# A change to a kernel

A Trainium2 kernel in raw Bass for eight cores. Each change is traced through the code before it is run; then its result is given, and at the end why.

## The inputs

The reference program's inputs, by name, type and shape, before any split over the cores:

~~~text
L0_attn_hidden_states: float32 [4, 256, 512]
L0_attn_q_codes: int32 [512, 4096]
L0_attn_q_scales: float32 [4, 4096]
L0_attn_k_codes: int32 [512, 1024]
L0_attn_k_scales: float32 [4, 1024]
L0_attn_v_codes: int32 [512, 1024]
L0_attn_v_scales: float32 [4, 1024]
L0_attn_o_codes: int32 [4096, 512]
L0_attn_o_scales: float32 [32, 512]
L0_ffn_W_gate: float16 [1792, 512]
L0_ffn_W_up: float16 [1792, 512]
L0_ffn_W_down: float16 [512, 1792]
~~~

## The kernel

This version passes the check below. Parts that the changes do not touch are left out, as marked.

~~~python
from contextlib import ExitStack
import concourse.bass as bass
from concourse import mybir
F32 = mybir.dt.float32
F32R = mybir.dt.float32r
F16 = mybir.dt.float16
I32 = mybir.dt.int32
ALU = mybir.AluOpType
ACT = mybir.ActivationFunctionType
CORES = 8
P = 128
BATCH, SEQ, HID = 4, 256, 512
OWN = BATCH * SEQ // CORES
EARLY = OWN // 2
TILES = SEQ // P
KT = HID // P
NH, NKV = 32, 8
HPG = NH // NKV
GROUPS = NKV
UNITS = 2 + HPG
ROWS = TILES + HPG
ADDED = KT - 1
PAIRS = HPG // 2
PW = P + SEQ
BLOCKS = [slice(0, P), slice(P, PW)]
LAST = GROUPS - 1
SCALED = [(g, 2) for g in range(LAST - 1)] + [(LAST - 1, 0), (LAST - 1, 1), (LAST - 1, 2), (LAST, 1)]
SUMMED = len(SCALED) - 1
VECTOR_HEADS = [(g, h) for g in range(LAST - 2) for h in (0, 1, 3)] + [
    (LAST - 2, 0), (LAST - 2, 3), (LAST - 2, 1), (LAST - 1, 3), (LAST, 0), (LAST, 2), (LAST, 3)]
VECTOR_NORMALISED = [0, LAST - 1, LAST]
TINY = 1e-30
M_DONE = 8
FFN = 1792
MT = FFN // P
CHUNK_TILES = [range(m, m + 2) for m in range(0, MT - 2, 2)] + [range(m, m + 1) for m in (MT - 2, MT - 1)]
CHUNKS = len(CHUNK_TILES)
CHW = 2 * OWN
HALF = HID // 2
DOWN_LOADS = [[slice(2 * c, 2 * c + 2) for c in part] for part in (range(4), range(4, 7))]
DOWN_LAG = 1
SCALE = P ** -0.5
EPS = 1e-5
CLOCK_START, CLOCK_FIRST, CLOCK_NORM, CLOCK_HALVES = 6, 4, 6, 1
OFFSET = -8.0
MASKED = 3.0e38
HIGHEST = 3.4e38
RING = 2
CODES = 3
V_RING = 3
K_BANK = [0, 1]
Q_BANK = [3, 4, 3, 2]
V_BANK = 2
OUT_BANK = [2, 0, 1, 4]
DRAIN_OUT_BANK = [[4, 0, 1, 4], [4, 0, 1, 2], [4, 0, 1]]
LAST_SCORE_BANK = [3, 2]
ROPE_COLS = [slice(0, 4 * P), slice(4 * P, 6 * P)]
ROPE_LAST = [1, 3]
def f(ap):
    return ap.bitcast(F32)
def layer_kernel(nc, x, x_own, kc, vc, vs, qc, us, oc, os_, vs_all, wg, wu, wd, rope_k, rope_q, causal, eye, out):
    with ExitStack() as whole:
        def sem(name):
            return whole.enter_context(nc.semaphore(name))
        def sb(name, shape, dt):
            return whole.enter_context(nc.sbuf_tensor(name, shape, dt))
        def tiles3(ap):
            return ap.rearrange("p (k c) -> p k c", k=KT)
        def ring(name, n, shape, dt):
            return [sb(f"{name}{i}", shape, dt) for i in range(n)]
        ps_u = [whole.enter_context(nc.psum_tensor(f"ps_u{i}", [P, 512], F32)) for i in range(5)]
        ps_s = [whole.enter_context(nc.psum_tensor(f"ps_s{i}", [P, 512], F32)) for i in range(2)]
        ps_pv = whole.enter_context(nc.psum_tensor("ps_pv", [P, 512], F32))
        xn2_banks = [ps_s[0], ps_u[4]]
        y_banks = [ps_pv, ps_s[1]]
        sum_banks = [*ps_s, ps_u[2], ps_u[3]]
        ident = sb("ident", [P, P], F32)
        cos_sb = sb("cos_sb", [P, ROWS * P], F32)
        sin_sb = sb("sin_sb", [P, ROWS * P], F32)
        rope_q_sb = sb("rope_q_sb", [P, 2, OWN], F32)
        mask = sb("mask", [P, PW], F32)
        unit_scale = sb("unit_scale", [P, GROUPS, 1 + HPG, KT], F32)
        out_scale = sb("out_scale", [P, KT, NH], F32)
        out_scale_m = sb("out_scale_m", [P, KT, NH], F32)
        v_scale_all = sb("v_scale_all", [P, NKV * P * KT // P], F32)
        v_most = sb("v_most", [P, 1], F32)
# ... lines 87 to 90 left out
        most = sb("most", [P, 1], F32)
        most_some = sb("most_some", [P, 1], F32)
        most_inv = sb("most_inv", [P, 1], F32)
        x_all = sb("x_all", [P, TILES, HID], F32)
        xn_32 = sb("xn_32", [P, KT, SEQ], F32)
        xn_hi = sb("xn_hi", [P, KT, SEQ], F16)
        xn_lo = sb("xn_lo", [P, KT, SEQ], F16)
        bn = sb("bn", [P, TILES + 1, 6], F32)
        mv = sb("mv", [P, TILES + 1, 2], F32)
        ln = sb("ln", [P, 6, TILES + 1], F32)
        k_codes = ring("k_codes", CODES, [P, KT, P], I32)
        v_codes = ring("v_codes", CODES, [P, KT * P], I32)
        v_scale = ring("v_scale", CODES, [P, KT * P], F32)
        q_codes = sb("q_codes", [P, CODES, HPG, KT, P], I32)
        o_codes = ring("o_codes", RING, [P, HPG, HID], I32)
        wk = ring("wk", RING, [P, KT, P], F16)
        wq = ring("wq", RING, [P, HPG, KT, P], F16)
        wv = ring("wv", RING, [P, KT, P], F32)
        wo = ring("wo", RING, [P, HPG, HID], F16)
        raw = ring("raw", RING, [P, ROWS * P], F32)
        swapped = ring("swapped", RING, [P, ROWS * P], F32)
        roped = ring("roped", RING, [P, ROWS * P], F32)
        v_sb = ring("v_sb", V_RING, [P, TILES, P], F32)
        prob = ring("prob", RING, [P, PAIRS, PW], F32)
        least = sb("least", [P, RING, PAIRS, 2], F32)
        rsum = sb("rsum", [P, RING, PAIRS, 2], F32)
        rinv = sb("rinv", [P, RING, PAIRS, 2], F32)
        prob_t = ring("prob_t", RING, [P, PAIRS, PW], F32)
        heads_hi = ring("heads_hi", RING, [P, PAIRS, TILES, 2, EARLY], F16)
        heads_lo = ring("heads_lo", RING, [P, PAIRS, TILES, 2, EARLY], F16)
        out_t = sb("out_t", [P, KT, OWN], F32)
        out_t_pool = sb("out_t_pool", [P, KT * OWN], F32)
        x_res = x_all[:, 0, :]
        out_scaled = [tiles3(x_all[:, 1, :]), sb("out_scaled1", [P, KT, OWN], F32)]
        gate_16 = q_codes[:].rearrange("p r h k d -> p (r h k d)").bitcast(F16)[:, 0:MT * KT * P].rearrange(
            "p (m k c) -> p m k c", m=MT, k=KT)
        up_16 = sb("up_16", [P, MT, KT, P], F16)
        down_16 = sb("down_16", [P, MT, HID], F16)
        down_32 = sb("down_32", [P, MT, HID], F32R)
        xn2_hi, xn2_lo = xn_hi[:, :, 0:OWN], xn_lo[:, :, 0:OWN]
        h_hi = ring("h_hi", 2, [P, CHW], F32R)
        h_lo = ring("h_lo", 2, [P, CHW], F32R)
        row_bufs = [swapped[t][:, 0:HID] for t in range(TILES)]
        x2, row2, y_sb = x_res, raw[0][:, 0:HID], raw[1][:, 0:HID]
        silu_bufs = [swapped[i][:, 0:CHW] for i in range(2)]
        hidden_bufs = [roped[i][:, 0:CHW] for i in range(2)]
        last_scaled = tiles3(raw[(LAST - 1) % RING][:, 0:HID])
        eps_sb = sb("eps_sb", [P, 1], F32)
        table_probe = sb("table_probe", [P, 4], F32)
        d_x = [sem(f"d_x{t}") for t in range(TILES)]
        d_own, d_id, d_mask, d_us = sem("d_own"), sem("d_id"), sem("d_mask"), sem("d_us")
        d_tab, d_tab_q, tab_q = sem("d_tab"), sem("d_tab_q"), sem("tab_q")
        d_k, d_v = ([sem(f"d_{n}{i}") for i in range(CODES)] for n in "kv")
        d_q = [[sem(f"d_q{i}_{j}") for j in range(PAIRS)] for i in range(CODES)]
        d_o = [sem(f"d_o{i}") for i in range(RING)]
        d_swap = [[sem(f"d_swap{i}_{p}") for p in range(2)] for i in range(RING)]
        d_os, d_vs = sem("d_os"), sem("d_vs")
        d_gate, d_up, d_down, d_out = sem("d_gate"), sem("d_up"), sem("d_down"), sem("d_out")
        ln_bn, ln_mv, ln_chain, ln_row, ln_t = sem("ln_bn"), sem("ln_mv"), sem("ln_chain"), sem("ln_row"), sem("ln_t")
        ln_root, eps_set = sem("ln_root"), sem("eps_set")
        ln_32, ln_hi, ln_lo = sem("ln_32"), sem("ln_hi"), sem("ln_lo")
        k_cast, q_cast, wv_prod, o_cast, o_cast_last, o_cast_v, down_cast = (
            sem(n) for n in ("k_cast", "q_cast", "wv_prod", "o_cast", "o_cast_last", "o_cast_v", "down_cast"))
        m_chain, m_ones, m_mm = sem("m_chain"), sem("m_ones"), sem("m_mm")
        u_mm, u_first, u_acc, v_mm, v_out = sem("u_mm"), sem("u_first"), sem("u_acc"), sem("v_mm"), sem("v_out")
        r_cos, r_sin, r_out = sem("r_cos"), sem("r_sin"), sem("r_out")
        s_mm, s_least, s_exp, s_inv, s_nrm, s_nrm_v = (
            sem(n) for n in ("s_mm", "s_least", "s_exp", "s_inv", "s_nrm", "s_nrm_v"))
        t_mm, t_copy, pv_mm, pv_hi, pv_lo = sem("t_mm"), sem("t_copy"), sem("pv_mm"), sem("pv_hi"), sem("pv_lo")
        o_mm, o_zero, o_acc, o_scaled, o_sum, o_t = (
            sem(n) for n in ("o_mm", "o_zero", "o_acc", "o_scaled", "o_sum", "o_t"))
        f_x2, f_gate, f_up, f_silu, f_h, f_hi, f_lo, f_down, f_y_mm, f_y = (
            sem(n) for n in ("f_x2", "f_gate", "f_up", "f_silu", "f_h", "f_hi", "f_lo", "f_down", "f_y_mm", "f_y"))
        def loaded(g, dmas, slots=CODES):
            return 16 * dmas * (g // slots + 1)
        def of_unit(g, u):
            return UNITS * g + u + 1
        def of_first(g, h=None):
            return (1 + HPG) * g + (1 if h is None else h + 2)
        def of_k(g, k):
            return (1 + HPG) * ADDED * g + k
        def of_q(g, h, k=ADDED):
            return of_k(g, ADDED) + 2 * ADDED * (h // 2) + 2 * (k - 1) + h % 2 + 1
        def of_head(g, h):
            return HPG * g + h + 1
        def of_pair(g, j):
            return 2 * g + j + 1
        def of_block(g, j, b):
            return 2 * PAIRS * g + 2 * j + b + 1
        def of_out(g, h, c=KT - 1):
            return KT * VECTOR_HEADS.index((g, h)) + c + 1
        def out_bank(g, h):
            if (g, h) == (LAST, HPG - 1):
                return ps_pv
            return ps_u[(OUT_BANK if active(g + 3) else DRAIN_OUT_BANK[g - LAST + 2])[h]]
        def score_bank(g, j):
            return ps_s[j] if g < GROUPS - 1 else ps_u[LAST_SCORE_BANK[j]]
        def ucols(u):
            return slice(u * P, (u + 1) * P)
        def of_head_rows(row, h):
            pairs = row[:, TILES * P:].rearrange("p (j t s c) -> p j t s c", j=PAIRS, t=TILES, s=2)
            return pairs[:, h // 2, :, h % 2, :]
        def k_term(k):
            return ps_u[K_BANK[k // 2]][:, (k % 2) * SEQ:(k % 2 + 1) * SEQ]
        def kcols(k):
            return slice(k * P, (k + 1) * P)
        def halves_of(ap):
            return ap.rearrange("p (t c) -> p t c", t=TILES)
        def active(g):
            return 0 <= g < GROUPS
        with nc.Block() as block:
            @block.sync
            def _(sp):
                def load_k(g):
                    n = g % CODES
                    if g >= CODES:
                        sp.wait_ge(k_cast, g - CODES + 1)
                    sp.dma_start(k_codes[n][:], kc[g]).then_inc(d_k[n], 16)
                def load_v(g):
                    n = g % CODES
                    if g >= CODES:
                        sp.wait_ge(wv_prod, g - CODES + 1)
                    sp.dma_start(v_codes[n][:], vc[g]).then_inc(d_v[n], 16)
                    sp.dma_start(v_scale[n][:], vs[g].partition_broadcast(P)).then_inc(d_v[n], 16)
                def load_q(g, j):
                    n, pair = g % CODES, slice(2 * j, 2 * j + 2)
                    if g >= CODES:
                        sp.wait_ge(q_cast, of_pair(g - CODES, j))
                    sp.dma_start(q_codes[:, n, pair], qc[g][:, pair]).then_inc(d_q[n][j], 16)
                def load_o(g):
                    n = g % RING
                    if g >= RING:
                        sp.wait_ge(o_cast, of_pair(g - RING, PAIRS - 1))
                    sp.dma_start(o_codes[n][:], oc[g]).then_inc(d_o[n], 16)
                def load_down(part):
                    for c in DOWN_LOADS[part]:
                        sp.dma_start(down_16[:, c], wd[:, c]).then_inc(d_down, 16)
                def swap_halves(g, p):
                    n, c = g % RING, ROPE_COLS[p]
                    sp.wait_ge(u_acc, of_q(g, ROPE_LAST[p]))
                    if g >= RING:
                        sp.wait_ge(r_out, of_pair(g - RING, p))
                    sp.dma_start(swapped[n][0:64, c], raw[n][64:128, c]).then_inc(d_swap[n][p], 16)
                    sp.dma_start(swapped[n][64:128, c], raw[n][0:64, c]).then_inc(d_swap[n][p], 16)
                for t in range(TILES):
                    sp.dma_start(x_all[:, t, :], x[t]).then_inc(d_x[t], 16)
                sp.dma_start(ident[:], eye).then_inc(d_id, 16)
                sp.dma_start(v_scale_all[:], vs_all).then_inc(d_vs, 16)
                sp.dma_start(unit_scale[:], us).then_inc(d_us, 16)
                load_k(0)
                load_q(0, 0)
                load_q(0, 1)
                load_v(0)
                sp.dma_start(rope_q_sb[:], rope_q).then_inc(d_tab_q, 16)
                for n, table in enumerate((cos_sb, sin_sb)):
                    sp.dma_start(table[:, 0:SEQ], rope_k[n]).then_inc(d_tab, 16)
                load_k(1)
                sp.dma_start(out_scale[:], os_).then_inc(d_os, 16)
                load_q(1, 0)
                load_q(1, 1)
                load_k(2)
                sp.dma_start(mask[:], causal).then_inc(d_mask, 16)
                for i in range(GROUPS):
                    swap_halves(i, 0)
                    if active(i + 1):
# ... lines 256 to 274 left out
                sp.dma_start(x_res, x_own).then_inc(d_own, 16)
                sp.wait_ge(q_cast, of_pair(GROUPS - 1, PAIRS - 1))
                sp.dma_start(gate_16, wg).then_inc(d_gate, 16)
                sp.dma_start(up_16[:], wu).then_inc(d_up, 16)
                for i in range(2):
                    half = slice(i * HALF, (i + 1) * HALF)
                    sp.wait_ge(f_y, i + 1)
                    sp.dma_start(out[:, half], y_sb[:, half]).then_inc(d_out, 16)
                sp.wait_ge(d_out, 32)
            @block.scalar
            def _(act):
                def copy(out, in_):
                    return act.activation(out, in_, ACT.Copy)
                def tables_of_queries():
                    act.wait_ge(d_tab_q, 16)
                    for n, table in enumerate((cos_sb, sin_sb)):
                        one = halves_of(rope_q_sb[:, n]).unsqueeze(2).broadcast_to([P, TILES, 2, EARLY])
                        for j in range(PAIRS):
                            pair = table[:, (TILES + 2 * j) * P:(TILES + 2 * j + 2) * P]
                            copy(pair.rearrange("p (t s c) -> p t s c", t=TILES, s=2), one).then_inc(tab_q, 1)
                def cast_q(g, j):
                    pair = slice(2 * j, 2 * j + 2)
                    act.wait_ge(d_q[g % CODES][j], loaded(g, 1))
                    if g == 1:
                        act.wait_ge(q_cast, PAIRS)
                    if g >= RING:
                        act.wait_ge(u_mm, of_unit(g - RING, 2 + 2 * j + 1))
                    act.activation(wq[g % RING][:, pair], q_codes[:, g % CODES, pair], ACT.Copy, bias=OFFSET).then_inc(q_cast, 1)
                def cast_o(g, j):
                    n, pair = g % RING, slice(2 * j, 2 * j + 2)
                    if j == 0:
                        act.wait_ge(d_o[n], loaded(g, 1, RING))
                    if g >= RING:
                        act.wait_ge(o_mm, of_head(g - RING, 2 * j + 1))
                    act.activation(wo[n][:, pair], o_codes[n][:, pair], ACT.Copy, bias=OFFSET).then_inc(o_cast, 1)
                def raw_free(g, p):
                    if g >= RING:
                        act.wait_ge(d_swap[g % RING][p], loaded(g - RING, 2, RING))
                        act.wait_ge(r_cos, of_pair(g - RING, p))
                def first_k(g):
                    if g == 0:
                        act.wait_ge(d_us, 16)
                    act.wait_ge(u_mm, of_unit(g, 0))
                    raw_free(g, 0)
                    act.activation(raw[g % RING][:, 0:SEQ], k_term(0), ACT.Copy, scale=unit_scale[:, g, 0, 0:1]).then_inc(u_first, 1)
                def first_q(g, h):
                    act.wait_ge(u_mm, of_unit(g, 2 + h))
                    raw_free(g, h // 2)
                    act.activation(of_head_rows(raw[g % RING], h), halves_of(ps_u[Q_BANK[h]][:, kcols(0)]), ACT.Copy,
                                   scale=unit_scale[:, g, 1 + h, 0:1]).then_inc(u_first, 1)
                def v_to_sbuf(g):
                    act.wait_ge(v_mm, g + 1)
                    if g >= V_RING:
                        act.wait_ge(pv_mm, g - V_RING + 1)
                    copy(v_sb[g % V_RING][:].rearrange("p t d -> p (t d)"), ps_u[V_BANK][:, 0:TILES * P]).then_inc(v_out, 1)
                def exps(g, j):
                    n = g % RING
                    act.wait_ge(s_least, of_block(g, j, 1))
                    for b in range(2):
                        p = prob[n][:, j, BLOCKS[b]]
                        act.activation(p, p, ACT.Exp, bias=least[:, n, j, b:b + 1], scale=-1.0,
                                       accum_out=rsum[:, n, j, b:b + 1]).then_inc(s_exp, 1)
                def prob_t_to_sbuf(g, j):
                    act.wait_ge(t_mm, of_pair(g, j))
                    if g >= RING:
                        act.wait_ge(pv_mm, g - RING + 1)
                    copy(prob_t[g % RING][:, j, :], ps_s[j][:, 0:PW]).then_inc(t_copy, 1)
                def heads_to_sbuf(g):
                    act.wait_ge(pv_mm, g + 1)
                    if g == 0:
                        act.wait_ge(m_chain, M_DONE)
                    if g >= RING:
                        act.wait_ge(o_mm, of_head(g - RING, HPG - 1))
                    act.activation(heads_hi[g % RING][:].rearrange("p j t s c -> p (j t s c)"), ps_pv[:], ACT.Copy,
                                   scale=most_inv[:]).then_inc(pv_hi, 1)
                def scale_output(n):
                    g, h = SCALED[n]
                    to = out_scaled[n % RING] if n < SUMMED else last_scaled
                    act.wait_ge(o_mm, of_head(g, h))
                    if RING <= n < SUMMED:
                        act.wait_ge(o_sum, n - RING + 1)
                    for c in range(KT):
                        act.activation(to[:, c, :], out_bank(g, h)[:, kcols(c)], ACT.Copy,
                                       scale=out_scale_m[:, c, HPG * g + h:HPG * g + h + 1]).then_inc(o_scaled, 1)
                def normed_hi(t):
                    act.wait_ge(ln_t, t + 1)
                    copy(xn_hi[:, :, ucols(t)], tiles3(ps_s[t][:])).then_inc(ln_hi, 1)
                def root(first, tiles):
                    act.wait_ge(ln_mv, first + tiles)
                    own = slice(first, first + tiles)
                    act.activation(ln[:, 0, own], mv[:, own, 1], ACT.Sqrt, bias=eps_sb[:]).then_inc(ln_root, 1)
                act.wait_ge(eps_set, 1)
                act.activation(table_probe[:, 0:1], eps_sb[:], ACT.Sqrt)
                root(0, TILES)
                act.activation(table_probe[:, 1:2], eps_sb[:], ACT.Exp)
                for t in range(TILES):
                    normed_hi(t)
                for t in range(TILES):
                    act.wait_ge(ln_lo, t + 1)
                    copy(xn_32[:, :, ucols(t)], tiles3(ps_s[t][:])).then_inc(ln_32, 1)
                first_k(0)
                for i in range(GROUPS):
                    g, b, s, o = i, i - 1, i - 2, i - 3
                    first_q(g, 0)
                    first_q(g, 1)
                    if i == 0:
                        tables_of_queries()
                    if i == 2:
                        cast_q(g, 1)
                    if active(o):
                        cast_o(o, 1)
                    if active(s):
                        prob_t_to_sbuf(s, 0)
                    if active(g + 1) and i > 2:
                        cast_q(g + 1, 0)
                    if active(s):
                        prob_t_to_sbuf(s, 1)
                    if s == 0:
                        cast_q(g + 1, 0)
                        heads_to_sbuf(s)
# ... lines 395 to 431 left out
                for i in range(2):
                    act.wait_ge(ln_t, TILES + i + 1)
                    copy(xn2_hi[:, 2 * i:2 * i + 2], halves_of(xn2_banks[i][:, 0:HALF])).then_inc(ln_hi, 1)
                for c, tiles in enumerate(CHUNK_TILES):
                    cols = slice(0, len(tiles) * OWN)
                    act.wait_ge(f_gate, c + 1)
                    if c >= 2:
                        act.wait_ge(f_h, c - 1)
                    act.activation(silu_bufs[c % 2][:, cols], ps_u[c % 2][:, cols], ACT.Silu).then_inc(f_silu, 1)
                    act.wait_ge(f_h, c + 1)
                    if c >= 2:
                        act.wait_ge(f_down, c - 1)
                    copy(h_hi[c % 2][:, cols], hidden_bufs[c % 2][:, cols]).then_inc(f_hi, 1)
            @block.vector
            def _(dve):
# ... lines 447 to 461 left out
                def statistics(first, rows):
                    for t, row in enumerate(rows, first):
                        if first == 0:
                            dve.wait_ge(d_x[t], 16)
                        dve.bn_stats(bn[:, t, :], row).then_inc(ln_bn, 1)
                    for t in range(first, first + len(rows)):
                        dve.wait_ge(ln_bn, t + 1)
                        dve.bn_aggr(mv[:, t, :], bn[:, t, :]).then_inc(ln_mv, 1)
                def normalise(t, rows, to):
                    dve.tensor_scalar(to, rows, mv[:, t, 0:1], ln[:, 5, t:t + 1], ALU.subtract, ALU.mult).then_inc(ln_row, 1)
                def product(out, codes, scale):
                    return dve.scalar_tensor_tensor(out=out, in0=codes, scalar=OFFSET, in1=scale, op0=ALU.add, op1=ALU.mult)
                def v_weights(g):
                    n = g % CODES
                    dve.wait_ge(d_v[n], loaded(g, 2))
                    if g >= RING:
                        dve.wait_ge(v_mm, g - RING + 1)
                    product(wv[g % RING][:].rearrange("p k d -> p (k d)"), v_codes[n][:], v_scale[n][:]).then_inc(wv_prod, 1)
                def add_output(g, h):
                    dve.wait_ge(o_mm, of_head(g, h))
                    for c in range(KT):
                        if g == 0 and h == 0:
                            dve.wait_ge(o_zero, 2)
                        else:
                            dve.wait_ge(o_acc, of_out(g, h, c) - KT)
                        dve.scalar_tensor_tensor(
                            out=out_t[:, c, :], in0=out_bank(g, h)[:, kcols(c)],
                            scalar=out_scale_m[:, c, HPG * g + h:HPG * g + h + 1], in1=out_t[:, c, :],
                            op0=ALU.mult, op1=ALU.add).then_inc(o_acc, 1)
                def cast_last_o():
                    n, pair = LAST % RING, slice(2, 4)
                    dve.wait_ge(d_o[n], loaded(LAST, 1, RING))
                    dve.wait_ge(o_mm, of_head(LAST - RING, 3))
                    dve.tensor_scalar(wo[n][:, pair], o_codes[n][:, pair], OFFSET, None, ALU.add).then_inc(o_cast_v, 1)
                def heads_rest(g):
                    n = g % RING
                    dve.wait_ge(pv_hi, g + 1)
                    hi, lo = (b[n][:].rearrange("p j t s c -> p (j t s c)") for b in (heads_hi, heads_lo))
                    dve.scalar_tensor_tensor(out=lo, in0=ps_pv[:], scalar=most_inv[:], in1=hi,
                                             op0=ALU.mult, op1=ALU.subtract).then_inc(pv_lo, 1)
                def largest_v_scale():
                    dve.wait_ge(d_vs, 16)
                    dve.tensor_reduce(v_most[:], v_scale_all[:], op=ALU.max, axis=mybir.AxisListType.X).then_inc(m_chain, 1)
                    dve.tensor_reduce(v_least[:], v_scale_all[:], op=ALU.min, axis=mybir.AxisListType.X).then_inc(m_chain, 1)
                    dve.wait_ge(m_chain, 2)
                    dve.scalar_tensor_tensor(out=v_size[:], in0=v_least[:], scalar=-1.0, in1=v_most[:],
                                             op0=ALU.mult, op1=ALU.max).then_inc(m_chain, 1)
                    dve.wait_ge(m_chain, 3)
                    dve.tensor_scalar(v_diag[:], ident[:], v_size[:], None, ALU.mult).then_inc(m_chain, 1)
                def largest_v_scale_inverse():
                    dve.wait_ge(m_mm, 1)
                    dve.tensor_reduce(most[:], ps_pv[:, 0:P], op=ALU.max, axis=mybir.AxisListType.X).then_inc(m_chain, 1)
                    dve.wait_ge(m_chain, 5)
                    dve.tensor_scalar(most_some[:], most[:], TINY, None, ALU.max).then_inc(m_chain, 1)
                    dve.wait_ge(m_chain, 6)
                    dve.reciprocal(most_inv[:], most_some[:]).then_inc(m_chain, 1)
                    dve.wait_ge(d_os, 16)
                    dve.tensor_scalar(out_scale_m[:], out_scale[:], most_some[:], None, ALU.mult).then_inc(m_chain, 1)
                    dve.wait_ge(m_chain, M_DONE)
                def other_term_k(g, k):
                    row = raw[g % RING][:, 0:SEQ]
                    if k == 1:
                        dve.wait_ge(u_first, of_first(g))
                    else:
                        dve.wait_ge(u_mm, of_unit(g, 1))
                        dve.wait_ge(u_acc, of_k(g, k - 1))
                    dve.scalar_tensor_tensor(out=row, in0=k_term(k), scalar=unit_scale[:, g, 0, k:k + 1], in1=row,
                                             op0=ALU.mult, op1=ALU.add).then_inc(u_acc, 1)
                def other_terms_q(g, j):
                    for k in range(1, KT):
                        for h in (2 * j, 2 * j + 1):
                            if k == 1:
                                dve.wait_ge(u_first, of_first(g, h))
                            else:
                                dve.wait_ge(u_acc, of_q(g, h, k - 1))
                            row = of_head_rows(raw[g % RING], h)
                            dve.scalar_tensor_tensor(
                                out=row, in0=halves_of(ps_u[Q_BANK[h]][:, kcols(k)]), scalar=unit_scale[:, g, 1 + h, k:k + 1],
                                in1=row, op0=ALU.mult, op1=ALU.add).then_inc(u_acc, 1)
                def maxima(g, j):
                    n = g % RING
                    if g == 0:
                        dve.wait_ge(d_mask, 16)
                    if g >= RING:
                        dve.wait_ge(t_mm, of_pair(g - RING, j))
                    dve.wait_ge(s_mm, of_pair(g, j))
                    for b, cols in enumerate(BLOCKS):
                        dve.tensor_tensor_reduce(
                            out=prob[n][:, j, cols], in0=score_bank(g, j)[:, cols], in1=mask[:, cols],
                            scale=1.0, scalar=HIGHEST, op0=ALU.add, op1=ALU.min,
                            accum_out=least[:, n, j, b:b + 1]).then_inc(s_least, 1)
                def inverse_sums(g):
                    n = g % RING
                    dve.wait_ge(s_exp, of_block(g, PAIRS - 1, 1))
                    dve.reciprocal(rinv[:, n], rsum[:, n]).then_inc(s_inv, 1)
                def normalise_probs(g):
                    n = g % RING
                    dve.wait_ge(s_inv, g + 1)
                    for j in range(PAIRS):
                        for b, cols in enumerate(BLOCKS):
                            dve.tensor_scalar(prob[n][:, j, cols], prob[n][:, j, cols], rinv[:, n, j, b:b + 1], None,
                                              ALU.mult).then_inc(s_nrm_v, 1)
# ... lines 564 to 655 left out
            def _(pool):
                def cast_k(g):
                    pool.wait_ge(d_k[g % CODES], loaded(g, 1))
                    if g >= RING:
                        pool.wait_ge(u_mm, of_unit(g - RING, 1))
                    pool.tensor_scalar(wk[g % RING][:], k_codes[g % CODES][:], OFFSET, 1.0, ALU.add, ALU.mult).then_inc(k_cast, 1)
                def rope_cos_part(g, p):
                    n, c = g % RING, ROPE_COLS[p]
                    pool.wait_ge(u_acc, of_q(g, ROPE_LAST[p]))
                    if g >= RING:
                        pool.wait_ge(s_mm, of_pair(g - RING, 1))
                    pool.tensor_tensor(roped[n][:, c], raw[n][:, c], cos_sb[:, c], ALU.mult).then_inc(r_cos, 1)
                def rope_sin_part(g, p):
                    n, c = g % RING, ROPE_COLS[p]
                    pool.wait_ge(d_swap[n][p], loaded(g, 2, RING))
                    pool.tensor_tensor(swapped[n][:, c], swapped[n][:, c], sin_sb[:, c], ALU.mult).then_inc(r_sin, 1)
                    pool.wait_ge(r_cos, of_pair(g, p))
                    pool.wait_ge(r_sin, of_pair(g, p))
                    pool.tensor_tensor(roped[n][:, c], roped[n][:, c], swapped[n][:, c], ALU.add).then_inc(r_out, 1)
                def normalise_probs(g):
                    n = g % RING
                    pool.wait_ge(s_inv, g + 1)
                    for j in range(PAIRS):
                        for b, cols in enumerate(BLOCKS):
                            pool.tensor_scalar(prob[n][:, j, cols], prob[n][:, j, cols], rinv[:, n, j, b:b + 1], 1.0,
                                               ALU.mult, ALU.mult).then_inc(s_nrm, 1)
                def sum_output(n):
                    pool.wait_ge(o_scaled, KT * (n + 1))
                    if n:
                        pool.wait_ge(o_sum, n)
                    pool.tensor_tensor(out_t_pool[:], out_t_pool[:], out_scaled[n % RING][:].rearrange("p c t -> p (c t)"),
                                       ALU.add).then_inc(o_sum, 1)
                def cast_first_q(j):
                    pair = slice(2 * j, 2 * j + 2)
                    pool.wait_ge(d_q[0][j], loaded(0, 1))
                    pool.tensor_scalar(wq[0][:, pair], q_codes[:, 0, pair], OFFSET, 1.0, ALU.add, ALU.mult).then_inc(q_cast, 1)
                def cast_last_o(g, j):
                    n, pair = g % RING, slice(2 * j, 2 * j + 2)
                    pool.wait_ge(d_o[n], loaded(g, 1, RING))
                    pool.wait_ge(o_mm, of_head(g - RING, 2 * j + 1))
                    pool.tensor_scalar(wo[n][:, pair], o_codes[n][:, pair], OFFSET, 1.0, ALU.add, ALU.mult).then_inc(o_cast_last, 1)
                def cast_down(m):
                    pool.tensor_scalar(down_32[:, m, :], down_16[:, m, :], 1.0, 1.0, ALU.mult, ALU.mult).then_inc(down_cast, 1)
# ... lines 699 to 732 left out
            def _(pe):
                def outputs_read(g, h):
                    if active(g):
                        if (g, h) in SCALED:
                            pe.wait_ge(o_scaled, KT * (SCALED.index((g, h)) + 1))
                        else:
                            pe.wait_ge(o_acc, of_out(g, h))
                def k_unit(g, u):
                    if g == 0:
                        pe.wait_ge(ln_lo, TILES)
                    pe.wait_ge(k_cast, g + 1)
                    if g:
                        pe.wait_ge(u_acc, of_k(g - 1, 2 * u + 1))
                    outputs_read(g - 4, 1 + u)
                    for k in (2 * u, 2 * u + 1):
                        for part in (xn_hi, xn_lo):
                            mm = pe.matmul(k_term(k), wk[g % RING][:, k, :], part[:, k, :], start=part is xn_hi, stop=part is xn_lo)
                    mm.then_inc(u_mm, 1)
                def q_unit(g, h):
                    pe.wait_ge(q_cast, of_pair(g, h // 2))
                    if h == 0 and g:
                        pe.wait_ge(u_acc, of_q(g - 1, 2))
                    if h == 1:
                        if g:
                            pe.wait_ge(u_acc, of_q(g - 1, 1))
                        outputs_read(g - 4, 3)
                    if h == 2:
                        pe.wait_ge(u_acc, of_q(g, 0))
                    if h == 3:
                        if g:
                            pe.wait_ge(v_out, g)
                        outputs_read(g - 3, 0)
                    for k in range(KT):
                        for part in (xn_hi, xn_lo):
                            mm = pe.matmul(halves_of(ps_u[Q_BANK[h]][:, kcols(k)]), wq[g % RING][:, h, k, :],
                                           halves_of(part[:, k, :])[:, :, 0:EARLY], start=part is xn_hi, stop=part is xn_lo)
                    mm.then_inc(u_mm, 1)
                def v_unit(g):
                    n = g % RING
                    pe.wait_ge(wv_prod, g + 1)
                    pe.wait_ge(u_acc, of_q(g, 3))
                    if g == 0:
                        pe.wait_ge(ln_32, TILES)
                    for t in range(TILES):
                        for k in range(KT):
                            mm = pe.matmul(ps_u[V_BANK][:, ucols(t)], xn_32[:, k, ucols(t)], wv[n][:, k, :],
                                           start=k == 0, stop=k == KT - 1)
                    mm.then_inc(v_mm, 1)
                def scores(g, j):
                    n = g % RING
                    queries = roped[n][:, TILES * P:].rearrange("p (j t c) -> p j t c", j=PAIRS, t=TILES)
                    pe.wait_ge(r_out, of_pair(g, j))
                    if g == GROUPS - 1:
                        pe.wait_ge(u_acc, of_q(g, 3))
                        if j:
                            pe.wait_ge(v_out, GROUPS)
                    elif g:
                        pe.wait_ge(t_copy, of_pair(g - 1, j))
                    for b, cols in enumerate(BLOCKS):
                        mm = pe.matmul(score_bank(g, j)[:, cols], queries[:, j, b, :],
                                       roped[n][:, 0:P * (b + 1)], start=True, stop=True)
                    mm.then_inc(s_mm, 1)
                def transposes(g, j):
                    n = g % RING
                    if g not in VECTOR_NORMALISED:
                        pe.wait_ge(s_nrm, of_block(g - 1, j, 1))
                    else:
                        pe.wait_ge(s_nrm_v, of_block(VECTOR_NORMALISED.index(g), j, 1))
                    if g == LAST:
                        pe.wait_ge(t_copy, of_pair(g - 1, j))
                    for c in range(PW // P):
                        mm = pe.transpose(ps_s[j][:, kcols(c)], prob[n][:, j, kcols(c)], ident[:])
                    mm.then_inc(t_mm, 1)
                def values(g):
                    n, v = g % RING, g % V_RING
                    pe.wait_ge(t_copy, of_pair(g, 1))
                    pe.wait_ge(v_out, g + 1)
                    if g:
                        pe.wait_ge(pv_lo, g)
                    else:
                        pe.wait_ge(m_chain, 5)
                    to = ps_pv[:].rearrange("p (j c) -> p j c", j=PAIRS)
                    pe.matmul(to, v_sb[v][:, 0, :], prob_t[n][:, :, 0:2 * P], start=True, stop=False)
                    pe.matmul(to[:, :, P:], v_sb[v][:, 1, :], prob_t[n][:, :, 2 * P:], start=False,
                              stop=True).then_inc(pv_mm, 1)
                def output(g, h):
                    n = g % RING
                    if h == 0:
                        pe.wait_ge(pv_lo, g + 1)
                    if g < LAST - 1:
                        pe.wait_ge(o_cast, of_pair(g, h // 2))
                    elif (g, h // 2) == (LAST, 1):
                        pe.wait_ge(o_cast_v, 1)
                    else:
                        pe.wait_ge(o_cast_last, of_pair(g - LAST + 1, h // 2))
                    if not active(g + 3):
                        if (g, h) == (LAST - 2, 3):
                            outputs_read(g, 0)
                        elif (g, h) == (LAST - 1, 3):
                            pe.wait_ge(s_least, of_block(LAST, PAIRS - 1, 1))
                        elif h < 3:
                            outputs_read(g - 1, 3 if h == 0 and g < LAST else h)
                    elif h == 0:
                        pe.wait_ge(v_out, g + 3)
                    else:
                        pe.wait_ge(u_acc, (of_k(g + 3, 1), of_k(g + 3, 3), of_q(g + 3, 1))[h - 1])
                    for c in range(KT):
                        for part in (heads_hi, heads_lo):
                            mm = pe.matmul(halves_of(out_bank(g, h)[:, kcols(c)]), wo[n][:, h, kcols(c)],
                                           part[n][:, h // 2, :, h % 2, :], start=part is heads_hi, stop=part is heads_lo)
                    mm.then_inc(o_mm, 1)
                def to_columns(t, rows, bank, tiles=KT):
                    pe.wait_ge(ln_row, t + 1)
                    for k in range(tiles):
                        mm = pe.transpose(bank[:, kcols(k)], rows[:, kcols(k)], ident[:])
                    mm.then_inc(ln_t, 1)
                def keep_clock_up(bank, products):
                    for _ in range(products):
                        pe.matmul(bank[:, 0:SEQ], ones[:], out_t_pool[:, 0:SEQ], start=True, stop=True)
                pe.wait_ge(m_ones, 1)
                pe.wait_ge(o_zero, 1)
                keep_clock_up(ps_pv, CLOCK_START)
                pe.wait_ge(d_id, 16)
                for t in range(TILES):
                    to_columns(t, row_bufs[t], ps_s[t])
                k_unit(0, 0)
                k_unit(0, 1)
                pe.wait_ge(m_chain, 4)
                pe.matmul(ps_pv[:, 0:P], ones[:], v_diag[:], start=True, stop=True).then_inc(m_mm, 1)
                for i in range(GROUPS):
                    b, s, o = i - 1, i - 2, i - 3
                    q_unit(i, 0)
                    q_unit(i, 1)
                    if active(o):
                        output(o, 0)
                        output(o, 1)
                    if i == 0:
                        pe.wait_ge(ln_32, TILES)
                        keep_clock_up(ps_s[0], CLOCK_FIRST)
                    if s == 0:
                        pe.wait_ge(m_chain, 5)
                        keep_clock_up(ps_pv, CLOCK_FIRST // 2)
                    if active(s):
                        transposes(s, 0)
                    if active(o):
                        output(o, 2)
                    if active(s):
                        transposes(s, 1)
                    if s == 0:
                        keep_clock_up(ps_pv, CLOCK_FIRST // 2)
                        values(s)
                    q_unit(i, 2)
# ... lines 885 to 931 left out
                def gate_up(c):
                    weights = ((gate_16, ps_u[c % 2], f_gate), (up_16, ps_u[2 + c % 2], f_up))
                    def products(w, bank, m, part):
                        for k in range(KT):
                            mm = pe.matmul(bank[:, m * OWN:(m + 1) * OWN], w[:, CHUNK_TILES[c][m], k, :], part[:, k, :],
                                           start=k == 0 and part is xn2_hi, stop=k == KT - 1 and part is xn2_lo)
                        return mm
# ... lines 939 to 945 left out
                    for w, bank, done in weights:
                        if c >= 2:
                            pe.wait_ge(f_silu if done is f_gate else f_h, c - 1)
                        for m in range(c == 0, len(CHUNK_TILES[c])):
                            products(w, bank, m, xn2_hi)
# ... lines 951 to 973 left out
def kernel(**inputs):
# ... lines 975 to 978 left out
    def halves(w):
        return w.reshape(w.shape[0], -1, P // 2, 2).swapaxes(2, 3).reshape(w.shape)
    k_s = halves(a["k_scales"]).reshape(KT, NKV, 1, P)
    q_s = halves(a["q_scales"]).reshape(KT, NKV, HPG, P)
    shared = {
        "kc": halves(a["k_codes"]).reshape(KT, P, NKV, P).transpose(2, 1, 0, 3),
        "vc": a["v_codes"].reshape(KT, P, NKV, P).transpose(2, 1, 0, 3).reshape(NKV, P, -1),
        "vs": a["v_scales"].reshape(KT, NKV, P).transpose(1, 0, 2).reshape(NKV, -1),
        "qc": halves(a["q_codes"]).reshape(KT, P, NKV, HPG, P).transpose(2, 1, 3, 0, 4),
        "us": np.concatenate([k_s, q_s], 2).transpose(3, 1, 2, 0),
# ... lines 989 to 1000 left out
    def allowed(queries, keys):
        return np.tile(np.where(keys[None, :] <= queries[:, None], 0.0, MASKED).astype(np.float32), (2, 1))
# ... lines 1003 to 1010 left out
            "rope_q": (np.stack([cos_q, sin_q], 1) * -SCALE).astype(np.float32),
            "causal": np.concatenate([allowed(own[0:EARLY], order[0:P]), allowed(own[EARLY:], order)], 1),
        }))
    hidden = a["hidden_states"]
    in_maps = []
    for core in range(CORES):
        order, own, tables = kinds[core % 2]
        tokens = hidden[core // 2]
        in_maps.append({
            "x": np.ascontiguousarray(tokens[order].reshape(TILES, P, HID)), "x_own": np.ascontiguousarray(tokens[own]),
            **tables, **shared,
        })
    nc = bacc.Bacc("TRN2", target_bir_lowering=False, num_devices=CORES)
    names = ["x", "x_own", "kc", "vc", "vs", "qc", "us", "oc", "os", "vs_all", "wg", "wu", "wd", "rope_k", "rope_q", "causal", "eye"]
    args = [nc.dram_tensor(n, in_maps[0][n].shape, mybir.dt.from_np(in_maps[0][n].dtype), kind="ExternalInput").ap()
            for n in names]
    y = nc.dram_tensor("y", (OWN, HID), F32, kind="ExternalOutput").ap()
    layer_kernel(nc, *args, y)
    r = run_bass_kernel_spmd(nc, in_maps, core_ids=list(range(CORES)))
    result = np.empty((BATCH, SEQ, HID), np.float32)
    for core in range(CORES):
        result[core // 2, kinds[core % 2][1]] = r.results[core]["y"]
    return result
~~~

## The check

Each version is built for the chip and then run in the instruction-level simulator with its race detector on. The run must end, and the outputs must be finite and agree with the reference within bounds. A version can fail by a data race, a semaphore race, a deadlock, NaN or inf, wrong values, a read of memory that it has not written, or a refusal by the build. The simulator fills memory that was never written with NaN and refuses most reads of bytes that still belong to an earlier tile.

## Change 1, to the kernel above

~~~diff
--- before.py
+++ after.py
@@ -71,6 +71,7 @@
         ps_u = [whole.enter_context(nc.psum_tensor(f"ps_u{i}", [P, 512], F32)) for i in range(5)]
         ps_s = [whole.enter_context(nc.psum_tensor(f"ps_s{i}", [P, 512], F32)) for i in range(2)]
         ps_pv = whole.enter_context(nc.psum_tensor("ps_pv", [P, 512], F32))
+        spread_banks = [ps_s[0], ps_s[1], ps_u[2], *([ps_s[0], ps_s[1]] * 2), ps_s[0]]
         xn2_banks = [ps_s[0], ps_u[4]]
         y_banks = [ps_pv, ps_s[1]]
         sum_banks = [*ps_s, ps_u[2], ps_u[3]]
@@ -100,7 +101,7 @@
         ln = sb("ln", [P, 6, TILES + 1], F32)
         k_codes = ring("k_codes", CODES, [P, KT, P], I32)
         v_codes = ring("v_codes", CODES, [P, KT * P], I32)
-        v_scale = ring("v_scale", CODES, [P, KT * P], F32)
+        v_scale = sb("v_scale", [P, GROUPS, KT * P], F32)
         q_codes = sb("q_codes", [P, CODES, HPG, KT, P], I32)
         o_codes = ring("o_codes", RING, [P, HPG, HID], I32)
         wk = ring("wk", RING, [P, KT, P], F16)
@@ -108,6 +109,7 @@
         wv = ring("wv", RING, [P, KT, P], F32)
         wo = ring("wo", RING, [P, HPG, HID], F16)
         raw = ring("raw", RING, [P, ROWS * P], F32)
+        v_scale_rows = raw[1][0:GROUPS, 0:KT * P]
         swapped = ring("swapped", RING, [P, ROWS * P], F32)
         roped = ring("roped", RING, [P, ROWS * P], F32)
         v_sb = ring("v_sb", V_RING, [P, TILES, P], F32)
@@ -144,7 +146,8 @@
         d_q = [[sem(f"d_q{i}_{j}") for j in range(PAIRS)] for i in range(CODES)]
         d_o = [sem(f"d_o{i}") for i in range(RING)]
         d_swap = [[sem(f"d_swap{i}_{p}") for p in range(2)] for i in range(RING)]
-        d_os, d_vs = sem("d_os"), sem("d_vs")
+        d_os, d_vs, d_vs_rows = sem("d_os"), sem("d_vs"), sem("d_vs_rows")
+        spread_mm, spread_out = sem("spread_mm"), sem("spread_out")
         d_gate, d_up, d_down, d_out = sem("d_gate"), sem("d_up"), sem("d_down"), sem("d_out")
         ln_bn, ln_mv, ln_chain, ln_row, ln_t = sem("ln_bn"), sem("ln_mv"), sem("ln_chain"), sem("ln_row"), sem("ln_t")
         ln_root, eps_set = sem("ln_root"), sem("eps_set")
@@ -211,7 +214,6 @@
                     if g >= CODES:
                         sp.wait_ge(wv_prod, g - CODES + 1)
                     sp.dma_start(v_codes[n][:], vc[g]).then_inc(d_v[n], 16)
-                    sp.dma_start(v_scale[n][:], vs[g].partition_broadcast(P)).then_inc(d_v[n], 16)
                 def load_q(g, j):
                     n, pair = g % CODES, slice(2 * j, 2 * j + 2)
                     if g >= CODES:
@@ -235,6 +237,7 @@
                 for t in range(TILES):
                     sp.dma_start(x_all[:, t, :], x[t]).then_inc(d_x[t], 16)
                 sp.dma_start(ident[:], eye).then_inc(d_id, 16)
+                sp.dma_start(v_scale_rows, vs).then_inc(d_vs_rows, 16)
                 sp.dma_start(v_scale_all[:], vs_all).then_inc(d_vs, 16)
                 sp.dma_start(unit_scale[:], us).then_inc(d_us, 16)
                 load_k(0)
@@ -285,6 +288,9 @@
             def _(act):
                 def copy(out, in_):
                     return act.activation(out, in_, ACT.Copy)
+                def spread_to_sbuf(g):
+                    act.wait_ge(spread_mm, g + 1)
+                    copy(v_scale[:, g, :], spread_banks[g][:]).then_inc(spread_out, 1)
                 def tables_of_queries():
                     act.wait_ge(d_tab_q, 16)
                     for n, table in enumerate((cos_sb, sin_sb)):
@@ -372,13 +378,22 @@
                 for t in range(TILES):
                     act.wait_ge(ln_lo, t + 1)
                     copy(xn_32[:, :, ucols(t)], tiles3(ps_s[t][:])).then_inc(ln_32, 1)
+                spread_to_sbuf(0)
+                spread_to_sbuf(1)
                 first_k(0)
+                spread_to_sbuf(2)
                 for i in range(GROUPS):
                     g, b, s, o = i, i - 1, i - 2, i - 3
                     first_q(g, 0)
                     first_q(g, 1)
                     if i == 0:
+                        spread_to_sbuf(3)
+                        spread_to_sbuf(4)
                         tables_of_queries()
+                        spread_to_sbuf(5)
+                    if i == 1:
+                        spread_to_sbuf(6)
+                        spread_to_sbuf(7)
                     if i == 2:
                         cast_q(g, 1)
                     if active(o):
@@ -473,10 +488,11 @@
                     return dve.scalar_tensor_tensor(out=out, in0=codes, scalar=OFFSET, in1=scale, op0=ALU.add, op1=ALU.mult)
                 def v_weights(g):
                     n = g % CODES
-                    dve.wait_ge(d_v[n], loaded(g, 2))
+                    dve.wait_ge(d_v[n], loaded(g, 1))
+                    dve.wait_ge(spread_out, g + 1)
                     if g >= RING:
                         dve.wait_ge(v_mm, g - RING + 1)
-                    product(wv[g % RING][:].rearrange("p k d -> p (k d)"), v_codes[n][:], v_scale[n][:]).then_inc(wv_prod, 1)
+                    product(wv[g % RING][:].rearrange("p k d -> p (k d)"), v_codes[n][:], v_scale[:, g, :]).then_inc(wv_prod, 1)
                 def add_output(g, h):
                     dve.wait_ge(o_mm, of_head(g, h))
                     for c in range(KT):
@@ -761,6 +777,8 @@
                     if h == 3:
                         if g:
                             pe.wait_ge(v_out, g)
+                        else:
+                            pe.wait_ge(spread_out, 3)
                         outputs_read(g - 3, 0)
                     for k in range(KT):
                         for part in (xn_hi, xn_lo):
@@ -788,6 +806,8 @@
                             pe.wait_ge(v_out, GROUPS)
                     elif g:
                         pe.wait_ge(t_copy, of_pair(g - 1, j))
+                    else:
+                        pe.wait_ge(spread_out, GROUPS)
                     for b, cols in enumerate(BLOCKS):
                         mm = pe.matmul(score_bank(g, j)[:, cols], queries[:, j, b, :],
                                        roped[n][:, 0:P * (b + 1)], start=True, stop=True)
@@ -849,6 +869,14 @@
                 def keep_clock_up(bank, products):
                     for _ in range(products):
                         pe.matmul(bank[:, 0:SEQ], ones[:], out_t_pool[:, 0:SEQ], start=True, stop=True)
+                def spread(g):
+                    if g == 0:
+                        pe.wait_ge(d_vs_rows, 16)
+                        pe.wait_ge(ln_32, TILES)
+                    if g >= 3:
+                        pe.wait_ge(spread_out, g - 1 if g > 4 else g - 2)
+                    pe.matmul(spread_banks[g][:], ident[0:GROUPS, g:g + 1].broadcast_to([GROUPS, P]), v_scale_rows,
+                              start=True, stop=True).then_inc(spread_mm, 1)
                 pe.wait_ge(m_ones, 1)
                 pe.wait_ge(o_zero, 1)
                 keep_clock_up(ps_pv, CLOCK_START)
@@ -859,6 +887,9 @@
                 k_unit(0, 1)
                 pe.wait_ge(m_chain, 4)
                 pe.matmul(ps_pv[:, 0:P], ones[:], v_diag[:], start=True, stop=True).then_inc(m_mm, 1)
+                spread(0)
+                spread(1)
+                spread(2)
                 for i in range(GROUPS):
                     b, s, o = i - 1, i - 2, i - 3
                     q_unit(i, 0)
@@ -867,8 +898,12 @@
                         output(o, 0)
                         output(o, 1)
                     if i == 0:
-                        pe.wait_ge(ln_32, TILES)
-                        keep_clock_up(ps_s[0], CLOCK_FIRST)
+                        spread(3)
+                        spread(4)
+                        spread(5)
+                    if i == 1:
+                        spread(6)
+                        spread(7)
                     if s == 0:
                         pe.wait_ge(m_chain, 5)
                         keep_clock_up(ps_pv, CLOCK_FIRST // 2)
@@ -1020,7 +1055,7 @@
             "x": np.ascontiguousarray(tokens[order].reshape(TILES, P, HID)), "x_own": np.ascontiguousarray(tokens[own]),
             **tables, **shared,
         })
-    nc = bacc.Bacc("TRN2", target_bir_lowering=False, num_devices=CORES)
+    nc = bacc.Bacc("TRN2", target_bir_lowering=False, num_devices=CORES, dynamic_dma_scratch_size=2048)
     names = ["x", "x_own", "kc", "vc", "vs", "qc", "us", "oc", "os", "vs_all", "wg", "wu", "wd", "rope_k", "rope_q", "causal", "eye"]
     args = [nc.dram_tensor(n, in_maps[0][n].shape, mybir.dt.from_np(in_maps[0][n].dtype), kind="ExternalInput").ap()
             for n in names]
~~~

### Trace

1. The hunks in order.
- `spread_banks` lists eight PSUM banks: s0, s1, u2, s0, s1, s0, s1, s0.
- `v_scale` changes from a ring of three [P, 512] tensors to one [P, 8, 512] tensor.
- `v_scale_rows = raw[1][0:GROUPS, 0:KT * P]` aliases partitions 0..7, columns 0..511 of `raw[1]`.
- New semaphores are `d_vs_rows`, `spread_mm` and `spread_out`.
- `load_v` loses its scale DMA, and one DMA `v_scale_rows <- vs` is added after `ident`.
- ACT gains `spread_to_sbuf(g)`: 0 and 1 before `first_k(0)`, 2 after it, 3 to 5 in i=0, 6 and 7 in i=1.
- `v_weights` waits for `loaded(g, 1)` and `spread_out >= g + 1`, and reads `v_scale[:, g, :]`.
- `q_unit(0, 3)` waits for `spread_out` 3, and `scores(0, j)` for `spread_out` 8.
- PE gains `spread(g)`: 0 to 2 before the loop, 3 to 5 in i=0 in place of the clock products, 6 and 7 in i=1.
- The DMA scratch becomes 2048.

2. Shapes and operands. `vs` has shape (NKV, 512) = (8, 512), which matches `v_scale_rows`. The stationary operand is `ident[0:8, g:g+1]` broadcast to [8, 128], and the moving operand is [8, 512]. Both start at partition 0 and are fp32. The output is [128, 512] fp32, one bank of 2 KiB. Column g of the identity picks row g and copies it to every partition, with the other seven rows multiplied by 0. The Trainium skill's TensorE page gives `lhsT.T @ rhs` and N at most 512, so the form is legal.

3. Space. `v_scale` grows from 3 × 2048 = 6144 to 8 × 2048 = 16384 bytes per partition, +10240. If the scratch was the 16 KiB carveout, it shrinks by 14336. Net growth is then negative. Some allocations are unprinted, so the total is not formed.

4. DMA counts. `d_v[n]` now rises 16 per group. `loaded(0, 1)` = 16, `loaded(3, 1)` = 32 and `loaded(7, 1)` with 7 // 3 = 2 is 48. Each equals the number of `load_v` calls on that slot times 16. No stale factor of two remains in `v_weights`.

5. Is `ident` loaded before `spread(0)` reads it? PE executes `pe.wait_ge(d_id, 16)` earlier, and `pe.wait_ge(d_vs_rows, 16)` covers the rows.

6. Banks s0 and s1 before the loop. Their earlier readers are the `normed_hi` copies, the low part and the `ln_32` copies. `spread(0)` waits `ln_32 >= TILES`, the last of these on ACT, each of which followed `ln_lo`. That closes s0 and s1. `spread(2)` is the first printed use of u2.

7. Bank reuse. `spread(3)` in s0 waits `spread_out` 1, the copy of 0. `spread(4)` in s1 waits 2, the copy of 1. `spread(5)` in s0 waits 4, the copy of 3. `spread(6)` in s1 waits 5, the copy of 4. `spread(7)` in s0 waits 6, the copy of 5. All are right. u2 passes to `q_unit(0, 3)` after `spread_out` 3, the copy of 2. `scores(0, j)` waits for all eight copies, and so protects both ps_s banks.

8. Progress. `spread(5)` needs the ACT copy of 3, which stands after `first_q(0, 0)` and `first_q(0, 1)`. These need `u_mm` 3 and 4, made by `q_unit(0, 0)` and `q_unit(0, 1)`, already issued on PE. `spread(6)` needs copy 4 and `spread(7)` copy 5, both in ACT's i=0. ACT copies 6 and 7 come after `first_q(1, 0)` and `first_q(1, 1)`, needing `u_mm` 9 and 10, from units PE issues before `spread(6)`. No cycle shows. The call of `scores(0, j)` is left out; b = i - 1 points to i=1, and nothing is rested on it.

9. Lifetime of `v_scale_rows`. Who else writes `raw[1]`? Group 1 does, since 1 % RING = 1. `first_k(1)` writes `raw[1][:, 0:256]` after `act.wait_ge(u_mm, of_unit(1, 0))`, which is 6 + 0 + 1 = 7. `raw_free(1, p)` waits for nothing, because g < RING. So this write needs only the first K unit of group 1.

10. `first_q(1, 0)` waits `u_mm` 6 + 2 + 1 = 9. Through `of_head_rows`, head 0 covers columns 256..319 and 384..447 of `raw[1]`. `first_q(1, 1)` waits 10 and writes 320..383 and 448..511. All three writes span 128 partitions, including 0..7, and together cover exactly columns 0..511 of the rows.

11. When does PE read them last? `spread(6)` and `spread(7)` sit in i=1, after `q_unit(1, 0)` and `q_unit(1, 1)`. The increments to 9 and 10 that release ACT come from matmuls ahead of `spread(6)` on PE. The read follows the increment, so `u_mm` cannot order the read before ACT's write.

12. Does another wait separate them? `spread(6)` waits `spread_out` 5 and `spread(7)` waits 6. On ACT, copies 0 to 5 precede `first_q(1, 0)`, and copies 6 and 7 follow `first_q(1, 1)`. ACT thus does not wait for `spread_mm` 7 or 8 before writing `raw[1]`. In the other direction, `q_unit(1, 0)` waits `u_acc` `of_q(0, 2)` = 14 and `q_unit(1, 1)` waits `of_q(0, 1)` = 9. Both are group 0 values and say nothing of group 1's raw rows. The engines are independent processors synchronised only by semaphores, as the Trainium skill's overview states. `first_q(1, 1)` on ACT and `spread(6)` or `spread(7)` on PE are unordered on the same bytes. The diff adds no wait to `first_k`, `first_q` or `raw_free`, whose bodies are printed in full.

13. Consequence for data. If ACT writes first, rows 6 and 7 hold K or Q terms in place of the V scales, and groups 6 and 7 get wrong weights. Spreads 0 to 5 in i=0 are issued ahead of `q_unit(1, 0)`. For spreads 0 to 5, ACT consumes copy 5 before `first_q(1, 0)`. Whether it also precedes `first_k(1)` is in lines left out.

14. Weighing. Arithmetic, banks, counts and progress hold in the printed lines. The one fault is the lifetime of the alias: `raw[1]` is rewritten for group 1 while spreads 6 and 7 still have to read it. Lack of order is present on every schedule, and the race detector would meet it in iteration 1, well before outputs are compared. Wrong values are the second symptom. The forecast is a data race in SBUF between ACT's `raw[1]` writes and PE's reads of `v_scale_rows`.

Verdict before the run: it fails with a data race (chance of passing: 4 in 100).

### Result

The version failed with a data race.

~~~text
RaceCondition: Single-core race (core 0)
READ(raw1) without proper synchronization with prior op WRITE(raw1) which is DVE instruction #36, but this READ is only synchronized with DVE instructions through #33.
Prior Instruction I-773 : DVE TensorScalarPtr wait:S[u_acc]>=17 out=[dt.float32@raw1_set:[[768, 128], [1, 256]]] in=[dt.float32@ps_u1_set+256:[[512, 128], [1, 256]], dt.float32@unit_scale_set+23:[[160, 128], [1, 1]], dt.float32@raw1_set:[[768, 128], [1, 256]]] op0=AluOpType.mult reverse0=False op1=AluOpType.add reverse1=False apply_transpose=False is_tensor_scalar_addr=False is_scalar_tensor_tensor=True is_tensor_tensor_scan=False negate_second_output=False  update:S[u_acc]++1
Current Instruction I-1778 :  PE Matmult wait:S[spread_out]>=5 out=[dt.float32@ps_s1_set:[[512, 128], [1, 512]]] in=[dt.float32@raw1_set:[[768, 8], [1, 512]], dt.float32@ident_set+6:[[128, 8], [0, 128]]] start_tensor_calc=True stop_tensor_calc=True tile_size=(32, 128) tile_position=(0, 0)  update:S[spread_mm]++1
~~~

## Trying a fix

Steps 11 and 12 found this lifetime fault. The reader is spread(6): ident offset 6, ps_s1, spread_out>=5. The writer is DVE's other_term_k(1, 3): ps_u1+256, unit_scale+23, u_acc>=17. The rows need storage that group 1 never writes, covering spread(7) too.

~~~diff
--- before.py
+++ after.py
@@ -110,5 +110,5 @@
         wo = ring("wo", RING, [P, HPG, HID], F16)
         raw = ring("raw", RING, [P, ROWS * P], F32)
-        v_scale_rows = raw[1][0:GROUPS, 0:KT * P]
+        v_scale_rows = sb("v_scale_rows", [GROUPS, KT * P], F32)[:]
         swapped = ring("swapped", RING, [P, ROWS * P], F32)
         roped = ring("roped", RING, [P, ROWS * P], F32)
~~~

With their own tensor, the rows are written only by their DMA, and d_vs_rows orders that before every spread. Neither ACT, DVE nor a swap DMA can then touch them. The tensor costs 2048 bytes per partition. If the scratch was 16384, the total still falls: 10240 - 14336 + 2048 = -2048. Bank waits and counts stay as traced. The remaining risk is a hidden fault in left-out lines after iteration 1, judged small. Chance of passing: 90 in 100.

The patched version passed the check.

The run confirms that separate rows clear the race, and that the added 2048 bytes per partition fit; the patched version was not run on a chip. The patch cures the fault and keeps the single DMA and all eight spreads. It gives up only the reuse of `raw[1]`. Holding `first_k(1)` until `spread_mm` reaches 8 would order its write after the reads too, but whether ACT would then hold back something that PE needs before `spread(7)` depends on left-out lines; it was not run.

## Why change 1 failed

The rule that decides the case is that engines are ordered only by semaphores. It comes from the Trainium skill's overview page.

Before the change, each group's scales had a ring slot in `v_scale`, filled by DMA, so writes to `raw[1]` could not reach them. After it, PE reads the rows out of `raw[1]` in `spread(6)` and `spread(7)`, and no wait holds group 1's writes on ACT and DVE until those reads are done.

A chip could be harmed: rows 6 and 7 could hold K or Q terms as scales (not run).

The trace in hindsight. Steps 9 to 12 decided it, by following the alias to its last reads. They name ACT's `first_k` and `first_q` as the writers. The reported writer is on DVE, a later write of the same kind that the trace never listed.

Step 13 is false in "Spreads 0 to 5 in i=0": 0 to 2 are issued before the loop, and 3 to 5 in i == 0. Its last sentence leaves the place of `first_k(1)` to left-out lines, openly.

The patched version supports the bank, count and progress closures of steps 4, 7 and 8 in the simulator, and its build shows that the space of step 3 suffices with the rows' own tensor added. The trace named no second fault, and the run showed none.

To carry over. When staged data is aliased onto a ring buffer, find the last read of the alias and list every engine's first writes to that slot. Then look for an order from that read to each write, made of semaphore waits or explicit drains.
